# A change to a kernel

A Trainium2 kernel in raw Bass. Each change is traced through the code before it is run; then its result is given, and at the end why.

## The inputs

From the reference program:

~~~python
kernel_name = 'mk_seq_postln_d1_jaxref_r8_c61703'
_drawn_inputs = setup_inputs
def setup_inputs(seed: int=0):
    np.random.seed(seed)
    _w = jnp.asarray
    def _L0_attn_setup():
        import jax, jax.numpy as jnp
        import numpy as np
        D_MODEL = 256
        N_HEADS = 16
        HEAD_DIM = D_MODEL // N_HEADS
        ROPE_THETA = 10000.0
        BATCH = 2
        SEQ_LEN = 256
        def _apply_rope(x):
            S = x.shape[2]
            inv_freq = 1.0 / ROPE_THETA ** (jnp.arange(0, HEAD_DIM, 2, dtype=jnp.float32) / HEAD_DIM)
            t = jnp.arange(S, dtype=jnp.float32)
            freqs = jnp.outer(t, inv_freq)
            cos = jnp.cos(freqs)
            sin = jnp.sin(freqs)
            x1 = x[..., 0::2]
            x2 = x[..., 1::2]
            rot = jnp.stack([x1 * cos - x2 * sin, x1 * sin + x2 * cos], axis=-1)
            return rot.reshape(x.shape)
        key = jax.random.key(seed)
        ks = jax.random.split(key, 5)
        scale = 1.0 / np.sqrt(D_MODEL)
        x = jax.random.normal(ks[0], (BATCH, SEQ_LEN, D_MODEL), dtype=jnp.float32)
        Wq = jax.random.normal(ks[1], (D_MODEL, D_MODEL), dtype=jnp.float32) * scale
        Wk = jax.random.normal(ks[2], (D_MODEL, D_MODEL), dtype=jnp.float32) * scale
        Wv = jax.random.normal(ks[3], (D_MODEL, D_MODEL), dtype=jnp.float32) * scale
        Wo = jax.random.normal(ks[4], (D_MODEL, D_MODEL), dtype=jnp.float32) * scale
        return {'x': x, 'Wq': Wq, 'Wk': Wk, 'Wv': Wv, 'Wo': Wo}
    _L0_attn_in = _L0_attn_setup()
    def _L0_ffn_setup():
        import jax, jax.numpy as jnp
        import numpy as np
        def _sparsify_2to4(h):
            B, S, I = h.shape
            g = h.reshape(B, S, I // 4, 4)
            a = jnp.abs(g)
            _, idx = jax.lax.top_k(a, 2)
            pos = jnp.arange(4)
            mask = (pos == idx[..., 0:1]) | (pos == idx[..., 1:2])
            return (g * mask.astype(g.dtype)).reshape(B, S, I)
        key = jax.random.key(seed)
        k1, k2, k3, k4 = jax.random.split(key, 4)
        B, S, H, I = (4, 256, 256, 1024)
        x = jax.random.normal(k1, (B, S, H), dtype=jnp.float32)
        w_gate = jax.random.normal(k2, (H, I), dtype=jnp.float32) / np.sqrt(H)
        w_up = jax.random.normal(k3, (H, I), dtype=jnp.float32) / np.sqrt(H)
        w_down = jax.random.normal(k4, (I, H), dtype=jnp.float32) / np.sqrt(I)
        return {'x': x, 'w_gate': w_gate, 'w_up': w_up, 'w_down': w_down}
    _L0_ffn_in = _L0_ffn_setup()
    _d = {'L0_attn_x': _L0_attn_in['x'], 'L0_attn_Wq': _L0_attn_in['Wq'], 'L0_attn_Wk': _L0_attn_in['Wk'], 'L0_attn_Wv': _L0_attn_in['Wv'], 'L0_attn_Wo': _L0_attn_in['Wo'], 'L0_ffn_w_gate': _L0_ffn_in['w_gate'], 'L0_ffn_w_up': _L0_ffn_in['w_up'], 'L0_ffn_w_down': _L0_ffn_in['w_down']}
    _x0 = _d['L0_attn_x']
    _d['L0_attn_x'] = jax.random.normal(jax.random.fold_in(jax.random.key(seed), 1), (8, 512, 256), dtype=_x0.dtype)
    del _x0
    return _d
def setup_inputs(seed=0):
    import zlib
    import numpy as np
    out = dict(_drawn_inputs(seed))
    spreads = {}
    factors = {}
    for name, (base, spread) in spreads.items():
        noise = np.random.default_rng([zlib.crc32(name.encode()), seed]).standard_normal(out[name].shape)
        drawn = base * np.exp(spread * noise) if base else spread * noise
        out[name] = jnp.asarray(drawn.astype(out[name].dtype))
    for name, factor in factors.items():
        out[name] = (out[name] * factor).astype(out[name].dtype)
    return out
~~~

## The kernel

This version passes the check below. Parts that the changes do not touch are left out, as marked.

~~~python
import itertools
from contextlib import ExitStack
import concourse.bass as bass
from concourse import mybir
f32 = mybir.dt.float32
f32r = mybir.dt.float32r
bf16 = mybir.dt.bfloat16
ALU = mybir.AluOpType
ACT = mybir.ActivationFunctionType
AX = mybir.AxisListType
P = 128
B, S, D = 8, 512, 256
H, DH = 16, 16
I = 1024
NT = S // P
NC = D // P
HH = H // 2
EPS = 1e-5
# ... lines 19 to 21 left out
ROWS = 64
# ... lines 23 to 65 left out
TILE_AT = [(part, k, at) for (k, part), at in zip(itertools.product(range(8), range(2)),
# ... lines 67 to 96 left out
class Shared:
    def __init__(self, nc, ctx):
        def sb(name, shape, dt=f32):
            return ctx.enter_context(nc.sbuf_tensor(name, shape, dt))
        def sem(name):
            return ctx.enter_context(nc.semaphore(name))
# ... lines 103 to 111 left out
        self.y_sb = sb("y_sb", [P, NT, D])
# ... lines 113 to 115 left out
        self.xh = [sb(f"xh{i}", [P, NC, S], f32r) for i in range(2)]
        self.xl = [sb(f"xl{i}", [P, NC, S], f32r) for i in range(2)]
# ... lines 118 to 124 left out
        self.pv_ps = ctx.enter_context(nc.psum_tensor("pv_ps", [P, S], f32))
        self.mi_ps = [ctx.enter_context(nc.psum_tensor(f"mi_ps{i}", [P, S], f32)) for i in range(3)]
# ... lines 127 to 129 left out
        self.mag = [self.part_h[:].bitcast(f32), self.prob13[:]]
        halves = self.oT_sb0[:].rearrange("p g n -> p (g n)").bitcast(bf16).rearrange("p (a k n) -> p a k n", a=2, n=S)
        self.c_x, self.c_yz = halves[:, 0], halves[:, 1]
# ... lines 133 to 139 left out
        self.xt_l = sem("xt_l")
        self.g_done = sem("g_done")
        self.u_done = sem("u_done")
        self.silu_s = sem("silu_s")
        self.h_s = sem("h_s")
        self.mag_s = sem("mag_s")
        self.cmp_s = sem("cmp_s")
        self.hm_hs = sem("hm_hs")
        self.hm_ls = [sem(f"hm_ls{a}") for a in range(HALVES)]
# ... lines 149 to 154 left out
        down = [t[:].rearrange("p a n -> p (a n)") for t in (self.xT_sb, self.qk_raw)]
        return [gate, up, *down]
    def compare_firsts(self, a, tok):
        nc, m, cmp_s = self.nc, self.mag[a][:, :, tok], self.cmp_s
        nc.vector.tensor_tensor(self.c_x[:, 0:4:2, tok], m[:, 0:4:2], m[:, 1:4:2], ALU.is_ge).then_inc(cmp_s, 1)
        nc.vector.tensor_tensor(self.c_yz[:, 0:2, tok], m[:, 0:2], m[:, 2:4], ALU.is_ge).then_inc(cmp_s, 1)
    def compare_rest(self, dve, a, tok, base):
        nc, m, c_x, cmp_s = self.nc, self.mag[a][:, :, tok], self.c_x, self.cmp_s
        nc.vector.tensor_tensor(self.c_yz[:, 2:4, tok], m[:, 0:2], m[:, 3:1:-1], ALU.is_ge).then_inc(cmp_s, 1)
        dve.wait_ge(cmp_s, base + 1)
        nc.vector.tensor_scalar(c_x[:, 1, tok], c_x[:, 0, tok], 1.0, None, ALU.add).then_inc(cmp_s, 1)
        nc.vector.tensor_scalar(c_x[:, 3, tok], c_x[:, 2, tok], -1.0, 1.0, ALU.mult, ALU.add).then_inc(cmp_s, 1)
        dve.wait_ge(cmp_s, base + 4)
        nc.vector.tensor_scalar(c_x[:, 0, tok], c_x[:, 0, tok], -1.0, 2.0, ALU.mult, ALU.add).then_inc(cmp_s, 1)
    def count_and_keep(self, dve, tok, base):
        nc, c_x, c_yz, c_st, cmp_s = self.nc, self.c_x, self.c_yz, self.c_st, self.cmp_s
        dve.wait_ge(cmp_s, base + 3)
        nc.vector.tensor_tensor(c_st[:, 0:2, tok], c_yz[:, 0:2, tok], c_yz[:, 2:4, tok], ALU.add).then_inc(cmp_s, 1)
        nc.vector.tensor_tensor(c_st[:, 2:4, tok], c_yz[:, 0:2, tok], c_yz[:, 3:1:-1, tok], ALU.add).then_inc(cmp_s, 1)
        dve.wait_ge(cmp_s, base + 8)
        nc.vector.tensor_tensor(c_yz[:, 0:2, tok], c_st[:, 0:2, tok], c_x[:, 0:2, tok], ALU.is_ge).then_inc(cmp_s, 1)
        nc.vector.tensor_tensor(c_yz[:, 2:4, tok], c_x[:, 2:4, tok], c_st[:, 2:4, tok], ALU.is_ge).then_inc(cmp_s, 1)
    def compare(self, dve, b, a, q):
        nc, h, c_yz, cmp_s = self.nc, self.h[a], self.c_yz, self.cmp_s
        base = CMP * (HALVES * b + a)
        tok = slice(0, S)
        if q == 0:
            dve.wait_ge(self.mag_s, NK * b + 4 * a + 4)
            if not (isinstance(b, int) and b == 0 and a == 0):
                dve.wait_ge(cmp_s, base)
            self.compare_firsts(a, tok)
        elif q == 1:
            self.compare_rest(dve, a, tok, base)
        elif q == 2:
            self.count_and_keep(dve, tok, base)
        else:
            dve.wait_ge(cmp_s, base + 10)
            for r in range(2):
                nc.vector.tensor_tensor(h[:, 2 * r:2 * r + 2, :], h[:, 2 * r:2 * r + 2, :],
                                        c_yz[:, 2 * r:2 * r + 2, :], ALU.mult).then_inc(cmp_s, 1)
def attention_phase(nc, x, xT, wqkvT, woT, cos, sin, ffn_weights, q_parts, k_parts, x1, shared):
    ctx = ExitStack()
    with ctx:
        def sb(name, shape, dt=f32):
            return ctx.enter_context(nc.sbuf_tensor(name, shape, dt))
        def sem(name):
            return ctx.enter_context(nc.semaphore(name))
# ... lines 202 to 210 left out
        mhalf = sb("mhalf", [P, NT])
        low_row = sb("low_row", [P, 2])
        xT_sb = shared.xT_sb
        xh, xl = shared.xh, shared.xl
# ... lines 215 to 234 left out
        y_sb = shared.y_sb
        stats = sb("stats", [P, NT, 6])
        meanvar = sb("meanvar", [P, NT, 2])
        vare = sb("vare", [P, NT])
        rstd = sb("rstd", [P, NT])
        mrstd = sb("mrstd", [P, NT])
        mx_ps, ex_ps = shared.mx_ps, shared.ex_ps
        pv_ps, mi_ps = shared.pv_ps, shared.mi_ps
# ... lines 243 to 277 left out
        stat = sem("stat")
        mv = sem("mv")
        rs = sem("rs")
        ln = sem("ln")
# ... lines 282 to 364 left out
        def _(sp):
# ... lines 366 to 380 left out
            def spill_part(b, i):
                a, odd = divmod(i, 2)
                dst = (q_parts, k_parts)[a][b % 2]
                high, low = [DH * e + DH // 2 * odd for e in ((1, 0), (0, 1))[a]]
# ... lines 385 to 454 left out
        def _(pool):
# ... lines 456 to 462 left out
            for hp in range(2):
# ... lines 464 to 469 left out
                nc.gpsimd.affine_select(out=half_id[rows], in_=half_id[rows], compare_op=ALU.not_equal, fill=1.0,
                                        base=0, pattern=[[ROWS, 2], [-1, P]], channel_multiplier=1).then_inc(idb_s, 1)
# ... lines 472 to 537 left out
        def _(act):
# ... lines 539 to 547 left out
            def ev_qk(b, t):
# ... lines 549 to 555 left out
                nc.scalar.activation(qk_raw[:, t % 2, :], bank_of("QK", b, t)[:], ACT.Copy,
                                     scale=0.25 if b > 0 and t < 2 else 1.0).then_inc(evacuated("QK", b, t), 1)
# ... lines 558 to 603 left out
            def spill_first_high(i):
                a, odd = divmod(i, 2)
                high = DH * (1, 0)[a] + DH // 2 * odd
# ... lines 607 to 634 left out
            def apply_norm(b, u):
                act.wait_ge(rs, LN_PER * (b + 1))
                for t in (2 * u, 2 * u + 1):
                    nc.scalar.activation(y_sb[:, t, :], y_sb[:, t, :], ACT.Identity, bias=mrstd[:, t:t + 1],
                                         scale=rstd[:, t:t + 1]).then_inc(ln, 1)
# ... lines 640 to 684 left out
            for g in range(G_FROM, G_TO):
# ... lines 686 to 698 left out
                for n in last_at(g - 1, [at for _, _, at in TILE_AT]):
                    part, k, _ = TILE_AT[n]
# ... lines 701 to 718 left out
        def _(dve):
# ... lines 720 to 809 left out
            def split_ffn_weight(n):
                j, w, a = n // 4, n // 2 % 2, n % 2
                part, c = divmod(j, NC)
                pair = (shared.gate, shared.up)[w]
                high, low = [pair[:, i, c, 4 * a:4 * a + 4, :] for i in range(2)]
# ... lines 815 to 826 left out
                nc.vector.tensor_tensor(shared.x1l[i // NC][:, i % NC, :], bank_of("X", B - 1, i)[:],
                                        shared.x1h[i // NC][:, i % NC, :].bitcast(f32),
                                        ALU.subtract).then_inc(evacuated("X", B - 1, i), 1)
# ... lines 830 to 857 left out
            for g in range(G_FROM, G_TO):
# ... lines 859 to 884 left out
                for n in last_at(g - 1, [at for _, _, at in TILE_AT]):
                    part, k, _ = TILE_AT[n]
# ... lines 887 to 896 left out
        def _(pe):
# ... lines 898 to 902 left out
            def three_terms(out, lh, ll, rh, rl):
                terms = [(a, r, c) for c in range(NC) for a, r in ((lh, rh), (lh, rl), (ll, rh))]
# ... lines 905 to 907 left out
            def project_qk(b, t):
# ... lines 909 to 913 left out
                tok, par = slice(P * t, P * t + P), b % 2
# ... lines 915 to 923 left out
            def project_v(b, t):
# ... lines 925 to 927 left out
                tok, par = slice(P * t, P * t + P), b % 2
# ... lines 929 to 968 left out
            def output_product(b, u):
# ... lines 970 to 975 left out
                for v in range(2):
                    tok = slice(P * (2 * u + v), P * (2 * u + v) + P)
# ... lines 978 to 980 left out
            def max_masks(b, f):
# ... lines 982 to 985 left out
                first, step = {Q3: (3, 1), Q02: (0, 3), Q1: (1, 2)}[kind]
# ... lines 987 to 1071 left out
            def first_tile(part, k):
# ... lines 1073 to 1083 left out
                terms = [(hl, x, c) for c in range(NC) for hl, x in ((0, shared.x1h), (0, shared.x1l), (1, shared.x1h))]
# ... lines 1085 to 1088 left out
            def other(op, b, i):
# ... lines 1090 to 1101 left out
                elif op == "X":
# ... lines 1103 to 1119 left out
            for g in range(G_FROM, G_TO):
                b, f = divmod(g - FILL_AT, SLOTS)
# ... lines 1122 to 1126 left out
                for j in range(NG):
                    if (b := batch_at(g, 5 * j + PV_FIRST_AT)) is not None:
                        pv_first(b, j)
                    if (b := batch_at(g, 5 * j + PV_REST_AT)) is not None:
                        pv_rest(b, j)
                for op, b, i in misc_at(g):
                    other(op, b, i)
                for n in last_at(g, [at for _, _, at in TILE_AT]):
                    part, k, _ = TILE_AT[n]
                    first_tile(part, k)
NK = I // P
HALVES = NK // 4
CMP = 12
HIGHS = 2 * HALVES
LN_STEPS = 4
# ... lines 1142 to 1147 stand in the diff
        def sb(name, shape, dt=f32):
            return ctx.enter_context(nc.sbuf_tensor(name, shape, dt))
        def sem(name):
            return ctx.enter_context(nc.semaphore(name))
        def ps(name, shape):
            return ctx.enter_context(nc.psum_tensor(name, shape, f32))
        wg_h, wg_l, wu_h, wu_l = [pair[:, part] for pair in (shared.gate, shared.up) for part in range(2)]
        wd_h, wd_l = [sb(n, [P, NK, D], f32r) for n in ("wd_h", "wd_l")]
        ident = shared.ident
        xr = shared.xr()
        xh, xl = shared.x1h, shared.x1l
        h = shared.h
        g_sb = sb("g_sb", [P, 2, S])
        y_sb = [shared.xT_sb[:].rearrange("p c (t d) -> p (c t) d", d=D), shared.y_sb[:]]
        mhalf = sb("mhalf2", [P, NT])
        vare = sb("vare2", [P, NT])
        mag = shared.mag
        hm_h = [shared.hm_h0, sb("hm_h1", [P, NK, S], f32r)]
        hm_l = [shared.hm_l0, sb("hm_l1", [P, NK, S], f32r)]
        stats = sb("stats2", [P, NT, 6])
        meanvar = [sb(f"meanvar2_{i}", [P, NT, 2]) for i in range(2)]
# ... lines 1169 to 1175 stand in the diff
        const_s = sem("f_const")
        xr_in = shared.xr_in
        y_in = sem("y_in")
        xt_done = shared.xt_done
        xt_h = shared.xt_h
        xt_l = shared.xt_l
        g_done = shared.g_done
        u_done = shared.u_done
        silu_s = shared.silu_s
        h_s = shared.h_s
        mag_s = shared.mag_s
        cmp_s = shared.cmp_s
        hm_hs = shared.hm_hs
        hm_ls = shared.hm_ls
        x1_res, x1_stat, x1_mv, x1_rs, x1_ln = [sem(f"f_x1_{n}") for n in ("res", "stat", "mv", "rs", "ln")]
        d_done = sem("d_done")
        res = sem("f_res")
        stat = sem("f_stat")
        mv = sem("f_mv")
# ... lines 1195 to 1206 stand in the diff
            def load_xr(b):
                sp.wait_ge(xt_done, NC * b)
                sp.dma_start(xr, x1[b].rearrange("(t p) d -> p t d", p=P)).then_inc(xr_in, 16)
            def load_y(b, par):
                sp.dma_start(y_sb[par], x1[b].rearrange("(t p) d -> p t d", p=P)).then_inc(y_in, 16)
            def iteration(b, par, X=True, Dn=True):
                if Dn and not (isinstance(b, int) and b == B - 1):
                    sp.wait_ge(y_in, 16 * (b + 1))
                    load_y(b + 1, 1 - par)
# ... lines 1216 to 1228 stand in the diff
            sp.wait_ge(x1_ln, NT)
            sp.dma_start(x1[B - 1].rearrange("(t p) d -> p t d", p=P), shared.y_sb[:]).then_inc(shared.x1_out, 16)
            sp.wait_ge(shared.x1_out, 16 * B)
            with sp.Fori(0, 2) as i:
# ... lines 1233 to 1240 stand in the diff
            pool.wait_ge(const_s, 1)
            def low_hm(b, par):
                pool.wait_ge(hm_hs, HIGHS * b + 2)
                nc.gpsimd.tensor_tensor(hm_l[par][:, 0:4, :], h[0][:], hm_h[par][:, 0:4, :].bitcast(f32),
                                        ALU.subtract).then_inc(hm_ls[0], 1)
            def deviation(b, par):
                wait_apart(pool, spare_pool, mv, NT * (b + 1))
                nc.gpsimd.tensor_scalar(vare[:], meanvar[par][:, :, 1], EPS, None, ALU.add).then_inc(rs, 1)
                wait_apart(pool, spare_pool, rs, LN_STEPS * b + 1)
                nc.gpsimd.tensor_tensor(rstd[par][:], vare[:], mhalf[:], ALU.pow).then_inc(rs, 1)
                wait_apart(pool, spare_pool, rs, LN_STEPS * b + 2)
                nc.gpsimd.tensor_tensor(mrstd[par][:], meanvar[par][:, :, 0], rstd[par][:], ALU.mult).then_inc(rs, 1)
                wait_apart(pool, spare_pool, rs, LN_STEPS * b + 3)
                nc.gpsimd.tensor_scalar(mrstd[par][:], mrstd[par][:], -1.0, None, ALU.mult).then_inc(rs, 1)
            pool.wait_ge(x1_mv, NT)
            nc.gpsimd.tensor_scalar(vare[:], meanvar[1][:, :, 1], EPS, None, ALU.add).then_inc(x1_rs, 1)
            pool.wait_ge(x1_rs, 1)
            nc.gpsimd.tensor_tensor(rstd[1][:], vare[:], mhalf[:], ALU.pow).then_inc(x1_rs, 1)
            pool.wait_ge(x1_rs, 2)
            nc.gpsimd.tensor_tensor(mrstd[1][:], meanvar[1][:, :, 0], rstd[1][:], ALU.mult).then_inc(x1_rs, 1)
            pool.wait_ge(x1_rs, 3)
            nc.gpsimd.tensor_scalar(mrstd[1][:], mrstd[1][:], -1.0, None, ALU.mult).then_inc(x1_rs, 1)
            with pool.Fori(0, 3) as i:
                low_hm(2 * i + 1, 1)
# ... lines 1265 to 1273 stand in the diff
            def high_down(a):
                nc.scalar.activation(wd_h[:, 4 * a:4 * a + 4, :].rearrange("p k d -> p (k d)"), raw[2 + a],
                                     ACT.Copy).then_inc(w_high, 1)
            def high_x(b, c, par):
                act.wait_ge(xt_done, NC * b + c + 1)
                nc.scalar.activation(xh[par][:, c, :], x_ps[:], ACT.Copy).then_inc(xt_h, 1)
            def silu(b, k):
                act.wait_ge(g_done, NK * b + k + 1)
                if not (isinstance(b, int) and b == 0 and k < 2):
                    act.wait_ge(h_s, NK * b + k - 1)
                nc.scalar.activation(g_sb[:, k % 2, :], g_ps[k % 2], ACT.Silu).then_inc(silu_s, 1)
            def magnitude(b, k):
                a = k // 4
                act.wait_ge(h_s, NK * b + k + 1)
                if k % 4 == 0 and not (isinstance(b, int) and b == 0):
                    act.wait_ge(cmp_s, CMP * (HALVES * (b - 1) + a) + 3)
                nc.scalar.activation(mag[a][:, k % 4, :], h[a][:, k % 4, :], ACT.Abs).then_inc(mag_s, 1)
            def high_hm(b, a, par):
                for r in range(2):
# ... lines 1293 to 1303 stand in the diff
                    nc.scalar.activation(y_sb[par][:, t, :], y_sb[par][:, t, :], ACT.Identity, bias=mrstd[par][:, t:t + 1],
                                         scale=rstd[par][:, t:t + 1]).then_inc(ln, 1)
            def apply_last_norm():
                y = shared.y_sb
                act.wait_ge(x1_rs, 4)
                for t in range(NT):
                    nc.scalar.activation(y[:, t, :], y[:, t, :], ACT.Identity, bias=mrstd[1][:, t:t + 1],
                                         scale=rstd[1][:, t:t + 1]).then_inc(x1_ln, 1)
            def iteration(b, par, G=True, X=True, Dn=True, norm=True):
                if G:
                    for k in range(NK):
                        silu(b + 1, k)
                        if k > 0:
                            magnitude(b + 1, k - 1)
                        if not norm and k in (1, 2):
                            high_down(k - 1)
                        if not norm and k == 6:
                            apply_last_norm()
                        if norm and k == 2:
                            apply_norm(b - 1, 1 - par)
                        if X and k in XT_AFTER:
                            high_x(b + 2, XT_AFTER[k], par)
                        if k == 3 and Dn:
                            high_hm(b, 1, par)
# ... lines 1328 to 1344 stand in the diff
            def last_residual():
                y = shared.y_sb
                dve.wait_ge(shared.x_in, 16 * B)
                for u in range(2):
                    half = y[:, 2 * u:2 * u + 2, :]
                    nc.vector.tensor_tensor(half, last_wo[u][:].rearrange("p (t d) -> p t d", t=2), half,
                                            ALU.add).then_inc(x1_res, 1)
                for t in range(NT):
                    dve.wait_ge(x1_res, t // 2 + 1)
                    nc.vector.bn_stats(stats[:, t, :], y[:, t, :]).then_inc(x1_stat, 1)
                for t in range(NT):
                    dve.wait_ge(x1_stat, t + 1)
                    nc.vector.bn_aggr(meanvar[1][:, t, :], stats[:, t, :]).then_inc(x1_mv, 1)
            def low_down(a):
                dve.wait_ge(w_high, 1 + a)
                nc.vector.tensor_tensor(wd_l[:, 4 * a:4 * a + 4, :].rearrange("p k d -> p (k d)"), raw[2 + a],
                                        wd_h[:, 4 * a:4 * a + 4, :].rearrange("p k d -> p (k d)").bitcast(f32),
                                        ALU.subtract).then_inc(w_low, 1)
            def low_x(b, c, par):
                dve.wait_ge(xt_h, NC * b + c + 1)
                nc.vector.tensor_tensor(xl[par][:, c, :], x_ps[:], xh[par][:, c, :].bitcast(f32),
                                        ALU.subtract).then_inc(xt_l, 1)
            def product(b, k):
                dve.wait_ge(silu_s, NK * b + k + 1)
                dve.wait_ge(u_done, NK * b + k + 1)
                if k % 4 == 0 and not (isinstance(b, int) and b == 0):
# ... lines 1371 to 1392 stand in the diff
                    dve.wait_ge(hm_hs, HIGHS * b + 3 + r)
                    nc.vector.tensor_tensor(hm_l[par][:, k:k + 2, :], h[1][:, 2 * r:2 * r + 2, :],
                                            hm_h[par][:, k:k + 2, :].bitcast(f32), ALU.subtract).then_inc(hm_ls[1], 1)
            def residual(b, t, par):
# ... lines 1397 to 1403 stand in the diff
            def mean_and_variance(b, par):
                for n in range(NT):
                    wait_apart(dve, spare_dve, stat, NT * b + n + 1)
                    nc.vector.bn_aggr(meanvar[par][:, n, :], stats[:, n, :]).then_inc(mv, 1)
            def residual_and_statistics(b, t, par):
                residual(b, t, par)
                if t:
                    statistics(b, t - 1, par)
# ... lines 1412 to 1421 stand in the diff
                        if k == 4 and Dn:
                            low_hm(b, par)
                        product(b + 1, k)
                        if isinstance(b, int) and b == 0 and k in (1, 2):
                            low_down(k - 1)
                        if isinstance(b, int) and b == 0 and k == 3:
                            last_residual()
                        if X and k in XT_AFTER:
                            low_x(b + 2, XT_AFTER[k], par)
                        if k < 3 and Dn:
                            shared.compare(dve, b, 1, k + 1)
                        if k >= 4:
                            shared.compare(dve, b + 1, 0, k - 4)
# ... lines 1435 to 1458 stand in the diff
                first = isinstance(b, int) and b == 0 and k < 2
                if k == 0:
                    pe.wait_ge(xt_l, NC * (b + 1))
                for dst, wh, wl, read, inc in ((g_ps, wg_h, wg_l, silu_s, g_done), (u_ps, wu_h, wu_l, h_s, u_done)):
                    if not first:
                        pe.wait_ge(read, NK * b + k - 1)
                    n = 0
                    for c in range(NC):
                        for w, xx in ((wh, xh), (wh, xl), (wl, xh)):
                            last = nc.tensor.matmul(dst[k % 2], w[:, c, k, :], xx[par][:, c, :],
# ... lines 1469 to 1497 stand in the diff
                    pe.wait_ge(w_low, 2)
                    for a in range(HALVES):
                        pe.wait_ge(hm_ls[a], (1 + a) * (b + 1))
                if t >= 2:
                    pe.wait_ge(res, NT * b + t - 1)
                tok = slice(P * t, P * t + P)
                n = 0
                for k in range(NK):
                    for hm, w in ((hm_h, wd_h), (hm_h, wd_l), (hm_l, wd_h)):
                        last = nc.tensor.matmul(d_ps[t % 2][:, 0:D], hm[par][:, k, tok], w[:, k, :],
                                                start=n == 0, stop=n == 3 * NK - 1)
                        n += 1
                last.then_inc(d_done, 1)
            def transpose_x(b, c):
                if c == 0:
                    pe.wait_ge(xr_in, 16 * (b + 1))
                pe.wait_ge(xt_l, NC * b + c)
                for t in range(NT):
                    last = nc.tensor.transpose(x_ps[:, P * t:P * t + P], xr[:, t, P * c:P * c + P], ident[:])
                last.then_inc(xt_done, 1)
            def iteration(b, par, G=True, X=True, Dn=True):
                if G:
                    for k in range(NK):
                        project(b + 1, k, 1 - par)
                        if X and k in XT_AFTER:
                            transpose_x(b + 2, XT_AFTER[k])
# ... lines 1524 to 1536 stand in the diff
    x1 = nc.dram_tensor("x1", (B, S, D), f32, kind="Internal").ap()
    gate, up = [w.rearrange("(c p) i -> p c i", p=P) for w in (wg, wu)]
    down = wd.rearrange("(a p j) d -> a p (j d)", a=HALVES, j=4)
    with ExitStack() as ctx:
        shared = Shared(nc, ctx)
        attention_phase(nc, x, xT, wqkvT, woT, cos, sin, [gate, up, *(down[a] for a in range(HALVES))],
                        q_parts, k_parts, x1, shared)
        ffn_phase(nc, x1, out, shared)
def kernel(**inputs):
# ... lines 1546 to 1567 left out
    out = nc.dram_tensor("out", (B, S, D), f32, kind="ExternalOutput").ap()
# ... lines 1569 to 1571 left out
~~~

## The check

Each version is built for the chip and then run in the instruction-level simulator with its race detector on. The run must end, and the outputs must be finite and agree with the reference within bounds. A version can fail by a data race, a semaphore race, a deadlock, NaN or inf, wrong values, a read of memory that it has not written, or a refusal by the build. The simulator fills memory that was never written with NaN and refuses most reads of bytes that still belong to an earlier tile.

## Change 1, to the kernel above

~~~diff
--- before.py
+++ after.py
@@ -1142,6 +1142,13 @@
 LAST_CMP = 11
 DOWN_AFTER = {5: (0,), 6: (1,), 7: (2, 3)}
 XT_AFTER = {1: 0, 5: 1}
+HALF = S // 2
+LAST_STEPS = [(u, 4 * a + j) for a in range(HALVES) for u in range(2) for j in range(4)]
+LAST_COMPARE_AFTER = {8: (0, 0), 9: (0, 1), 10: (1, 0), 11: (1, 1), 13: (2, 0), 14: (2, 1)}
+LEFT_COMPARE_AFTER = {0: 1, 2: 2, 4: 3}
+LEFT_HIGH_AFTER, LEFT_LOW_AFTER = 6, 7
+LEFT_DOWN_AFTER = {10: (0,), 12: (1,), 15: (2, 3)}
+LEFT_RESIDUAL_AFTER = {12: 0, 14: 1}
 def ffn_phase(nc, x1, out, shared):
     ctx = ExitStack()
     with ctx:
@@ -1169,7 +1176,7 @@
         rstd = [sb(f"rstd2_{i}", [P, NT]) for i in range(2)]
         mrstd = [sb(f"mrstd{i}", [P, NT]) for i in range(2)]
         g_ps, u_ps = [[banks[:, i, :] for banks in (shared.mx_ps, shared.ex_ps)] for i in range(2)]
-        d_ps, x_ps = shared.mi_ps[0:2], shared.pv_ps
+        d_ps, x_ps, e_ps = shared.mi_ps[0:2], shared.pv_ps, shared.mi_ps[2]
         last_wo = [shared.mi_ps[USES["Wo", B - 1, u][0]] for u in range(2)]
         w_high = sem("f_w_high")
         w_low = sem("f_w_low")
@@ -1195,12 +1202,13 @@
         rs = sem("f_rs")
         ln = sem("f_ln")
         y_out = sem("y_out")
+        last_g, last_u, last_silu, last_h, last_mag, last_high, last_low0, last_low1, last_down, last_res, last_stat, last_mv, last_rs, last_ln = [
+            sem(f"last_{n}") for n in ("g", "u", "silu", "h", "mag", "high", "low0", "low1", "down", "res", "stat", "mv", "rs", "ln")]
         ln_dve = sem("f_ln_dve")
         spare_pool, spare_dve, spare_sp = sem("f_spare_pool"), sem("f_spare_dve"), sem("f_spare_sp")
-        def down_bank(b, t):
-            if isinstance(b, int) and b == B - 1:
-                return (g_ps[0], g_ps[1], u_ps[0], u_ps[1])[t]
-            return d_ps[t % 2][:]
+        def last_down_bank(t):
+            return (e_ps[:, 0:D], e_ps[:, D:], g_ps[0][:, 0:D], g_ps[1][:, 0:D])[t]
+        last_meanvar, last_rstd, last_mrstd = meanvar[1], rstd[1], mrstd[1]
         block = ctx.enter_context(nc.Block())
         @block.sync
         def _(sp):
@@ -1216,13 +1224,17 @@
                 if X:
                     load_xr(b + 3)
                 if Dn:
-                    if isinstance(b, int) and b == B - 1:
-                        sp.wait_ge(ln, NT * b + 2)
-                        sp.wait_ge(ln_dve, 2)
-                    else:
-                        sp.wait_ge(ln, NT * (b + 1))
+                    sp.wait_ge(ln, NT * (b + 1))
                     sp.dma_start(out[b].rearrange("(t p) d -> p t d", p=P), y_sb[par]).then_inc(y_out, 16)
                     wait_apart(sp, spare_sp, y_out, 16 * (b + 1))
+            def store_last():
+                for u in range(2):
+                    sp.wait_ge(last_ln, 2 if u == 0 else 3)
+                    if u:
+                        sp.wait_ge(ln_dve, 1)
+                    sp.dma_start(out[B - 1, HALF * u:HALF * u + HALF].rearrange("(t p) d -> p t d", p=P),
+                                 y_sb[1][:, 2 * u:2 * u + 2, :]).then_inc(y_out, 16)
+                sp.wait_ge(y_out, 16 * (B + 1))
             load_xr(2)
             sp.wait_ge(w_low, 2)
             load_y(0, 0)
@@ -1233,8 +1245,9 @@
                 iteration(2 * i, 0)
                 iteration(2 * i + 1, 1)
             iteration(4, 0)
-            for b in range(5, B):
+            for b in range(5, B - 1):
                 iteration(b, b % 2, X=False)
+            store_last()
         @block.gpsimd
         def _(pool):
             nc.gpsimd.memset(mhalf[:], -0.5).then_inc(const_s, 1)
@@ -1265,9 +1278,23 @@
                 deviation(2 * i, 0)
                 low_hm(2 * i + 2, 0)
                 deviation(2 * i + 1, 1)
-            low_hm(7, 1)
+            for u in range(2):
+                tok = slice(HALF * u, HALF * u + HALF)
+                pool.wait_ge(last_high, u + 1)
+                nc.gpsimd.tensor_tensor(hm_l[1][:, 0:4, tok], h[0][:, :, tok], hm_h[1][:, 0:4, tok].bitcast(f32),
+                                        ALU.subtract).then_inc(last_low0, 1)
             deviation(6, 0)
-            deviation(7, 1)
+            for u in range(2):
+                tiles = slice(2 * u, 2 * u + 2)
+                pool.wait_ge(last_mv, 2 * u + 2)
+                nc.gpsimd.tensor_scalar(vare[:, tiles], last_meanvar[:, tiles, 1], EPS, None, ALU.add).then_inc(last_rs, 1)
+                pool.wait_ge(last_rs, LN_STEPS * u + 1)
+                nc.gpsimd.tensor_tensor(last_rstd[:, tiles], vare[:, tiles], mhalf[:, tiles], ALU.pow).then_inc(last_rs, 1)
+                pool.wait_ge(last_rs, LN_STEPS * u + 2)
+                nc.gpsimd.tensor_tensor(last_mrstd[:, tiles], last_meanvar[:, tiles, 0], last_rstd[:, tiles],
+                                        ALU.mult).then_inc(last_rs, 1)
+                pool.wait_ge(last_rs, LN_STEPS * u + 3)
+                nc.gpsimd.tensor_scalar(last_mrstd[:, tiles], last_mrstd[:, tiles], -1.0, None, ALU.mult).then_inc(last_rs, 1)
         @block.scalar
         def _(act):
             raw = shared.raw_weights()
@@ -1293,11 +1320,47 @@
                     act.wait_ge(cmp_s, CMP * (HALVES * b + a) + 11 + r)
                     nc.scalar.activation(hm_h[par][:, 4 * a + 2 * r:4 * a + 2 * r + 2, :], h[a][:, 2 * r:2 * r + 2, :],
                                          ACT.Copy).then_inc(hm_hs, 1)
-            def last_high_hm(b, par):
-                for u in range(2):
-                    tok = slice(D * u, D * u + D)
-                    act.wait_ge(cmp_s, CMP * (HALVES * b + 1) + LAST_CMP * (u + 1))
-                    nc.scalar.activation(hm_h[par][:, 4:NK, tok], h[1][:, :, tok], ACT.Copy).then_inc(hm_hs, 1)
+            def last_tile(n):
+                act.wait_ge(last_g, n + 1)
+                if n < 2:
+                    act.wait_ge(h_s, NK * (B - 1) + n - 1)
+                else:
+                    act.wait_ge(last_h, n - 1)
+                nc.scalar.activation(g_sb[:, n % 2, 0:HALF], g_ps[n % 2][:, 0:HALF], ACT.Silu).then_inc(last_silu, 1)
+            def last_magnitude(n):
+                u, k = LAST_STEPS[n]
+                a, tok = k // 4, slice(HALF * u, HALF * u + HALF)
+                act.wait_ge(last_h, n + 1)
+                if u == 0 and k % 4 == 0:
+                    act.wait_ge(cmp_s, CMP * (HALVES * (B - 2) + a) + 3)
+                nc.scalar.activation(mag[a][:, k % 4, tok], h[a][:, k % 4, tok], ACT.Abs).then_inc(last_mag, 1)
+            def last_high_hm(i):
+                a, u = divmod(i, 2)
+                tok = slice(HALF * u, HALF * u + HALF)
+                act.wait_ge(cmp_s, CMP * HALVES * (B - 1) + LAST_CMP * (i + 1))
+                nc.scalar.activation(hm_h[1][:, 4 * a:4 * a + 4, tok], h[a][:, :, tok], ACT.Copy).then_inc(last_high, 1)
+            def last_apply_norm(u, tiles):
+                act.wait_ge(last_rs, LN_STEPS * (u + 1))
+                for t in tiles:
+                    nc.scalar.activation(y_sb[1][:, t, :], y_sb[1][:, t, :], ACT.Identity, bias=last_mrstd[:, t:t + 1],
+                                         scale=last_rstd[:, t:t + 1]).then_inc(last_ln, 1)
+            def last_batch():
+                for n in range(2 * NK):
+                    last_tile(n)
+                    if n > 0:
+                        last_magnitude(n - 1)
+                    if n == 4:
+                        apply_norm(5, 1)
+                    if n == LEFT_HIGH_AFTER:
+                        high_hm(B - 2, 1, 0)
+                    for i in range(3):
+                        if n - 1 in LAST_COMPARE_AFTER and LAST_COMPARE_AFTER[n - 1] == (i, 1):
+                            last_high_hm(i)
+                last_magnitude(2 * NK - 1)
+                last_high_hm(3)
+                last_apply_norm(0, (0, 1))
+                apply_norm(B - 2, 0)
+                last_apply_norm(1, (2,))
             def apply_norm(b, par, tiles=range(NT)):
                 act.wait_ge(rs, LN_STEPS * (b + 1))
                 for t in tiles:
@@ -1328,17 +1391,12 @@
                         if k == 7:
                             magnitude(b + 1, 7)
                             high_hm(b + 1, 0, 1 - par)
-                else:
-                    last_high_hm(b, par)
-                    apply_norm(b - 1, 1 - par)
             iteration(0, 0, norm=False)
             with act.Fori(0, 2) as i:
                 iteration(2 * i + 1, 1)
                 iteration(2 * i + 2, 0)
             iteration(5, 1)
-            iteration(6, 0, X=False)
-            iteration(7, 1, G=False, X=False)
-            apply_norm(7, 1, range(0, NT, 2))
+            last_batch()
         @block.vector
         def _(dve):
             raw = shared.raw_weights()
@@ -1371,22 +1429,49 @@
                     dve.wait_ge(hm_ls[k // 4], (1 + k // 4) * b)
                 nc.vector.tensor_tensor(h[k // 4][:, k % 4, :], u_ps[k % 2], g_sb[:, k % 2, :],
                                         ALU.mult).then_inc(h_s, 1)
-            def last_compare(b, u):
-                base = CMP * (HALVES * b + 1) + LAST_CMP * u
-                tok = slice(D * u, D * u + D)
-                if u == 0:
-                    dve.wait_ge(mag_s, NK * (b + 1))
-                dve.wait_ge(cmp_s, base)
-                shared.compare_firsts(1, tok)
-                shared.compare_rest(dve, 1, tok, base)
-                shared.count_and_keep(dve, tok, base)
-                dve.wait_ge(cmp_s, base + 10)
-                nc.vector.tensor_tensor(h[1][:, :, tok], h[1][:, :, tok], shared.c_yz[:, :, tok], ALU.mult).then_inc(cmp_s, 1)
-            def last_low_hm(b, par, u):
-                tok = slice(D * u, D * u + D)
-                dve.wait_ge(hm_hs, HIGHS * b + 3 + u)
-                nc.vector.tensor_tensor(hm_l[par][:, 4:NK, tok], h[1][:, :, tok],
-                                        hm_h[par][:, 4:NK, tok].bitcast(f32), ALU.subtract).then_inc(hm_ls[1], 1)
+            def last_product(n):
+                u, k = LAST_STEPS[n]
+                a, tok = k // 4, slice(HALF * u, HALF * u + HALF)
+                dve.wait_ge(last_silu, n + 1)
+                dve.wait_ge(last_u, n + 1)
+                if u == 0 and k % 4 == 0:
+                    dve.wait_ge(hm_ls[a], (1 + a) * (B - 1))
+                nc.vector.tensor_tensor(h[a][:, k % 4, tok], u_ps[n % 2][:, 0:HALF], g_sb[:, n % 2, 0:HALF],
+                                        ALU.mult).then_inc(last_h, 1)
+            def last_compare(i, part):
+                a, u = divmod(i, 2)
+                base = CMP * HALVES * (B - 1) + LAST_CMP * i
+                tok = slice(HALF * u, HALF * u + HALF)
+                if part == 0:
+                    dve.wait_ge(last_mag, 4 * (i + 1))
+                    dve.wait_ge(cmp_s, base)
+                    shared.compare_firsts(a, tok)
+                    shared.compare_rest(dve, a, tok, base)
+                else:
+                    shared.count_and_keep(dve, tok, base)
+                    dve.wait_ge(cmp_s, base + 10)
+                    nc.vector.tensor_tensor(h[a][:, :, tok], h[a][:, :, tok], shared.c_yz[:, :, tok],
+                                            ALU.mult).then_inc(cmp_s, 1)
+            def last_low_hm(i):
+                a, u = divmod(i, 2)
+                tok = slice(HALF * u, HALF * u + HALF)
+                dve.wait_ge(last_high, i + 1)
+                nc.vector.tensor_tensor(hm_l[1][:, 4 * a:4 * a + 4, tok], h[a][:, :, tok],
+                                        hm_h[1][:, 4 * a:4 * a + 4, tok].bitcast(f32),
+                                        ALU.subtract).then_inc(last_low1, 1)
+            def last_residual_and_statistics(u):
+                for t in (2 * u, 2 * u + 1):
+                    dve.wait_ge(last_down, max(t + 1, 2))
+                    if t == 0:
+                        dve.wait_ge(y_in, 16 * B)
+                    nc.vector.tensor_tensor(y_sb[1][:, t, :], last_down_bank(t), y_sb[1][:, t, :],
+                                            ALU.add).then_inc(last_res, 1)
+                for t in (2 * u, 2 * u + 1):
+                    dve.wait_ge(last_res, t + 1)
+                    nc.vector.bn_stats(stats[:, t, :], y_sb[1][:, t, :]).then_inc(last_stat, 1)
+                for t in (2 * u, 2 * u + 1):
+                    dve.wait_ge(last_stat, t + 1)
+                    nc.vector.bn_aggr(last_meanvar[:, t, :], stats[:, t, :]).then_inc(last_mv, 1)
             def low_hm(b, par):
                 for r in range(2):
                     k = 4 + 2 * r
@@ -1397,7 +1482,7 @@
                 dve.wait_ge(d_done, NT * b + t + 1)
                 if t == 0:
                     dve.wait_ge(y_in, 16 * (b + 1))
-                nc.vector.tensor_tensor(y_sb[par][:, t, :], down_bank(b, t)[:, 0:D], y_sb[par][:, t, :], ALU.add).then_inc(res, 1)
+                nc.vector.tensor_tensor(y_sb[par][:, t, :], d_ps[t % 2][:, 0:D], y_sb[par][:, t, :], ALU.add).then_inc(res, 1)
             def statistics(b, t, par):
                 dve.wait_ge(res, NT * b + t + 1)
                 nc.vector.bn_stats(stats[:, t, :], y_sb[par][:, t, :]).then_inc(stat, 1)
@@ -1412,10 +1497,30 @@
                 if t == NT - 1:
                     statistics(b, t, par)
                     mean_and_variance(b, par)
-            def last_apply_norm(b, par, t):
-                dve.wait_ge(rs, LN_STEPS * b + 2)
-                nc.vector.tensor_scalar(y_sb[par][:, t, :], y_sb[par][:, t, :], meanvar[par][:, t, 0:1],
-                                        rstd[par][:, t:t + 1], ALU.subtract, ALU.mult).then_inc(ln_dve, 1)
+            def last_apply_norm(t):
+                dve.wait_ge(last_rs, LN_STEPS + 2)
+                nc.vector.tensor_scalar(y_sb[1][:, t, :], y_sb[1][:, t, :], last_meanvar[:, t, 0:1],
+                                        last_rstd[:, t:t + 1], ALU.subtract, ALU.mult).then_inc(ln_dve, 1)
+            def last_batch():
+                for n in range(2 * NK):
+                    if n == LEFT_LOW_AFTER:
+                        low_hm(B - 2, 0)
+                    last_product(n)
+                    if n in LEFT_COMPARE_AFTER:
+                        shared.compare(dve, B - 2, 1, LEFT_COMPARE_AFTER[n])
+                    if n in LAST_COMPARE_AFTER:
+                        last_compare(*LAST_COMPARE_AFTER[n])
+                    if n in LEFT_RESIDUAL_AFTER:
+                        residual_and_statistics(B - 2, LEFT_RESIDUAL_AFTER[n], 0)
+                for part in range(2):
+                    last_compare(3, part)
+                last_low_hm(2)
+                last_low_hm(3)
+                for t in (2, 3):
+                    residual_and_statistics(B - 2, t, 0)
+                for u in range(2):
+                    last_residual_and_statistics(u)
+                last_apply_norm(3)
             def iteration(b, par, G=True, X=True, Dn=True):
                 if G:
                     for k in range(NK):
@@ -1435,24 +1540,13 @@
                         if Dn and k in DOWN_AFTER:
                             for t in DOWN_AFTER[k]:
                                 residual_and_statistics(b, t, par)
-                    if not (isinstance(b, int) and b + 1 == B - 1):
-                        shared.compare(dve, b + 1, 1, 0)
-                else:
-                    last_compare(b, 0)
-                    last_compare(b, 1)
-                    for u in range(2):
-                        last_low_hm(b, par, u)
-                    for t in range(NT):
-                        residual_and_statistics(b, t, par)
-                    for t in range(1, NT, 2):
-                        last_apply_norm(b, par, t)
+                    shared.compare(dve, b + 1, 1, 0)
             iteration(0, 0)
             with dve.Fori(0, 2) as i:
                 iteration(2 * i + 1, 1)
                 iteration(2 * i + 2, 0)
             iteration(5, 1)
-            iteration(6, 0, X=False)
-            iteration(7, 1, G=False, X=False)
+            last_batch()
         @block.tensor
         def _(pe):
             def project(b, k, par):
@@ -1469,29 +1563,45 @@
                                                     start=n == 0, stop=n == 3 * NC - 1)
                             n += 1
                     last.then_inc(inc, 1)
-            def down_last(b, par):
-                def terms(tiles, ks, pairs, first=False, last=False):
-                    for t in tiles:
-                        tok = slice(P * t, P * t + P)
-                        todo = [(hm, w, k) for k in ks for hm, w in pairs]
-                        for n, (hm, w, k) in enumerate(todo):
-                            product = nc.tensor.matmul(down_bank(b, t)[:, 0:D], hm[par][:, k, tok], w[:, k, :],
-                                                       start=first and n == 0, stop=last and n == len(todo) - 1)
-                        if last:
-                            product.then_inc(d_done, 1)
-                high = ((hm_h, wd_h), (hm_h, wd_l))
-                low = ((hm_l, wd_h),)
-                pe.wait_ge(h_s, NK * (b + 1))
-                pe.wait_ge(hm_hs, HIGHS * b + 2)
-                terms(range(NT), range(4), high, first=True)
-                pe.wait_ge(hm_ls[0], b + 1)
-                terms(range(NT), range(4), low)
-                for u in range(2):
-                    tiles = (2 * u, 2 * u + 1)
-                    pe.wait_ge(hm_hs, HIGHS * b + 3 + u)
-                    terms(tiles, range(4, NK), high)
-                    pe.wait_ge(hm_ls[1], 2 * b + 1 + u)
-                    terms(tiles, range(4, NK), low, last=True)
+            def project_last(n):
+                u, k = LAST_STEPS[n]
+                tok = slice(HALF * u, HALF * u + HALF)
+                if n == 0:
+                    pe.wait_ge(xt_l, NC * B)
+                for dst, wh, wl, batch_read, read, inc in ((g_ps, wg_h, wg_l, silu_s, last_silu, last_g),
+                                                           (u_ps, wu_h, wu_l, h_s, last_h, last_u)):
+                    if n < 2:
+                        pe.wait_ge(batch_read, NK * (B - 1) + n - 1)
+                    else:
+                        pe.wait_ge(read, n - 1)
+                    terms = [(w, xx, c) for c in range(NC) for w, xx in ((wh, xh), (wh, xl), (wl, xh))]
+                    for m, (w, xx, c) in enumerate(terms):
+                        last = nc.tensor.matmul(dst[n % 2][:, 0:HALF], w[:, c, k, :], xx[1][:, c, tok], start=m == 0,
+                                                stop=m == len(terms) - 1)
+                    last.then_inc(inc, 1)
+            def down_last(t):
+                tok, u = slice(P * t, P * t + P), t // 2
+                todo = []
+                for a in range(HALVES):
+                    todo += [(hm_h, w, k, ("high", a)) for k in range(4 * a, 4 * a + 4) for w in (wd_h, wd_l)]
+                    todo += [(hm_l, wd_h, k, ("low", a)) for k in range(4 * a, 4 * a + 4)]
+                for n, (hm, w, k, (what, a)) in enumerate(todo):
+                    if k == 4 * a and (what == "low" or w is wd_h):
+                        if what == "high":
+                            pe.wait_ge(last_high, 2 * a + u + 1)
+                        else:
+                            pe.wait_ge((last_low0, last_low1)[a], u + 1)
+                    last = nc.tensor.matmul(last_down_bank(t), hm[1][:, k, tok], w[:, k, :], start=n == 0,
+                                            stop=n == len(todo) - 1)
+                last.then_inc(last_down, 1)
+            def last_batch():
+                for n in range(2 * NK):
+                    project_last(n)
+                    for t in LEFT_DOWN_AFTER.get(n, ()):
+                        down(B - 2, t, 0)
+                pe.wait_ge(last_silu, 2 * NK)
+                for t in range(NT):
+                    down_last(t)
             def down(b, t, par):
                 if t == 0:
                     pe.wait_ge(x1_res, 2)
@@ -1524,13 +1634,10 @@
                         if Dn and k in DOWN_AFTER:
                             for t in DOWN_AFTER[k]:
                                 down(b, t, par)
-                else:
-                    down_last(b, par)
             with pe.Fori(0, 3) as i:
                 iteration(2 * i, 0)
                 iteration(2 * i + 1, 1)
-            iteration(6, 0, X=False)
-            iteration(7, 1, G=False, X=False)
+            last_batch()
 def build(nc, x, xT, wqkvT, woT, wg, wu, wd, cos, sin, out):
     q_parts = nc.dram_tensor("q_parts", (2, H, 2 * DH, S), f32, kind="Internal").ap()
     k_parts = nc.dram_tensor("k_parts", (2, H, 2 * DH, S), f32, kind="Internal").ap()
~~~

### Trace

1. Hunks in order.
- Constants: HALF=256, LAST_STEPS, and the `*_AFTER` maps.
- `e_ps = mi_ps[2]`.
- Fourteen `last_*` semaphores; `down_bank` becomes `last_down_bank`; aliases onto meanvar[1], rstd[1], mrstd[1].
- SP: plain `ln` wait, `store_last`, loop to B-2.
- Pool: batch 7 lows and deviations by token half.
- ACT: `last_tile`, `last_magnitude`, `last_high_hm`, `last_apply_norm`, `last_batch`.
- DVE: `last_product`, `last_compare`, `last_low_hm`, `last_residual_and_statistics`, `last_batch`; the compare at the end of an iteration is now unconditional.
- PE: `project_last`, `down_last`, `last_batch`; iterations 6 and 7 are gone everywhere.

2. LAST_STEPS. n=0..3 is u0 k0..3, n=4..7 is u1 k0..3, n=8..11 is u0 k4..7, n=12..15 is u1 k4..7. So group i=n//4 equals 2a+u, as in `a, u = divmod(i, 2)`. All 16 (u,k) pairs occur once.

3. PE entry. The loop ends at batch index 5, having projected batch 6 and transposed batch 7 into parity 1. n=0 waits xt_l 16; low_x for batch 7 runs in DVE iteration(5), giving 2*8=16. At n=0 it also waits silu_s and h_s at 55, at n=1 56; batches 0..6 give exactly 56. n=2 waits last_silu 1 and last_h 1, which are tile 0's readers of bank 0. n=15 waits 14, tile 13. Each bank's rewrite follows its reader. The output `[:, 0:HALF]` stays in one bank, and ACT or DVE reads the other parity's bank.

4. ACT `last_tile`. g_sb[n%2] is rewritten after h_s 55/56, then last_h n-1: the product that read the slot. Does DVE ever wait for a silu behind it? last_product(n) waits last_silu n+1, and last_tile(n) needs only product n-2. No cycle.

5. h rewrites. n=0 waits hm_ls[0] ≥ 7, from Pool low_hm(6,0) at i=2, inside the loop. n=8 waits hm_ls[1] ≥ 14, from DVE low_hm(6,0) at n=7. That one waits hm_hs 27 and 28, from ACT high_hm(6,1,0) at n=6, which waits cmp_s 167 and 168 from DVE compare q=3 at n=4. ACT at n=6 first needs last_h 6, products 0..5, all issued before DVE n=7. The chain moves forward. n=4 and n=12 write the other token half, covered by the waits at n=0 and n=8.

6. mag rewrites. n=0 waits cmp_s 12*12+3=147, n=8 waits 159. The readers of mag are the first three increments of each compare. 159 comes from q=1 at DVE n=0. Closed for both halves by one wait each.

7. cmp_s count. Batches 0..6 give 14*12=168. last_compare base = 12*2*7+11*i = 168+11i. Its increments: 2 firsts, 4 rest, 4 in count_and_keep, 1 multiply: 11 = LAST_CMP. Inner waits base+1, +3, +8, +10 each name their producer; +4 names the earlier reader of `c_x[:, 0]`, which the next instruction rewrites. Split parts share c_x, c_yz, c_st; could another compare come in between? Order is (0,0),(0,1),(1,0),(1,1),(2,0),(2,1), then i=3 after the loop, and the left compare ends at n=4. No overlap.

8. last_mag waits: i=0 wants 4 at DVE n=8, i=1 wants 8 at n=10, i=2 wants 12 at n=13. ACT's magnitude(11) runs in its n=12 turn before last_high_hm(1), which waits on DVE n=11. i=3 wants 16: magnitude(15) follows last_high_hm(2), met by DVE n=14. Nothing circular.

9. hm_h[1] overwrites. last_high_hm(0) runs in ACT turn 10. Did PE finish down(5), the old reader? apply_norm(5,1) at n=4 waits rs 24, hence mv 24, hence d_done for batch 5. ScalarE is strict FIFO per the Trainium skill's TensorE page, so the write comes later. Pool's and DVE's hm_l[1] writes follow last_high, so they inherit it.

10. Leftover down(6). PE n=10 waits hm_ls[0] 7 and hm_ls[1] 14: both reached. d_ps[0] and d_ps[1] were last read by residual(5,2/3), in DVE order before last_product(0), and PE has already waited last_h 9. At n=15 down(6,2) and (6,3) wait res 25 and 26, from residual(6,0) at DVE n=12 and residual(6,1) at n=14, which wait d_done 25 (PE n=10) and 26 (PE n=12). Fine.

11. `down_last`. Waits for a tile of half u: last_high u+1, last_low0 u+1, last_high 3+u, last_low1 u+1. Producers: last_high i+1 from ACT, last_low0 from Pool, last_low1 from DVE i=2,3. Each matches its half. Per tile 16+8 = 24 matmuls, the same three terms over eight k.

12. PSUM banks in `down_last`. Tiles 0 and 1 share mi_ps[2]. Tile 1's start clears bits of the whole bank but not data, as the Trainium skill's PSUM page says; tile 0's group has stopped, so nothing later accumulates there. Could DVE read tile 0 while PE writes tile 1 in that bank? `last_down, max(t + 1, 2)` holds it. Tiles 2 and 3 go to g_ps[0]=mx_ps[:,0] and g_ps[1]=ex_ps[:,0]; `pe.wait_ge(last_silu, 2 * NK)` puts all readers before. DVE reading tile 2 against PE tile 3 is two banks. Previous content of mi_ps[2] may be last_wo; down's x1_res 2 wait precedes on PE.

13. Statistics and constants. Residual tiles wait y_in 128: SP iteration(6) issues load_y(7,1) before its ln wait and after out(5)'s y_out 96. meanvar[1] is overwritten after last_low0, which Pool issues after deviation(5), whose third step, the last meanvar reader, was waited. rstd[1]/mrstd[1] were read by apply_norm(5) in ACT turn 4, before last_high. The stats buffer: bn_aggr(6) precedes DVE residuals whose last_res is waited.

14. Pool tail: deviation(6) waits mv 28, then last_mv 2 and 4. Its vare reader is complete (rs+2 waited). last_rs runs 1..4, 5..8; waits 1,2,3,5,6,7 agree. ACT waits 4 and 8; DVE's `LN_STEPS + 2`=6 is rstd for u=1. DVE normalises tile 3 with mean and rstd, ACT tiles 0, 1, 2. Operands are disjoint columns.

15. ACT tail: last_apply_norm(0) needs last_rs 4, Pool after deviation(6), which needs DVE residuals 6,2 and 6,3, issued after last_low_hm(3), after last_high_hm(3). ACT has already issued that. apply_norm(6) gives ln 28; SP then stores batch 6, then `store_last` waits last_ln 2, then 3 with ln_dve 1. y_out ends at 112+32=144=16*9, a wait on the full sum, so two stores in flight cannot meet it early.

16. Operands: Pool touches SBUF only; DVE takes one PSUM input each time. No SBUF growth. Functions called before their textual definition (down, apply_norm) are closures bound by call time. Whether `HALF` is used in omitted lines cannot be seen. Fourteen more semaphores look harmless.

17. Weighing: no fault found. Riskiest new access is the shared e_ps bank, closed by `dve.wait_ge(last_down, max(t + 1, 2))`; next is g_ps reuse, closed by the last_silu 16 wait. The forecast is that the version passes.

Verdict before the run: it passes the check (chance of passing: 88 in 100).

### Result

The version passed the check.

## Why change 1 passed

A near version failed with a data race:

~~~text
PsumBankConflict: PSUM bank conflict (core 0): DVE READ(mi_ps2) and the earlier PE WRITE(mi_ps2) both use PSUM bank 7, partitions 0-31, and nothing orders them: the earlier instruction is PE instruction #4736 and engine DVE is only synchronized with PE instructions through #4712.
Prior Instruction I-9479 :  PE Matmult out=[dt.float32@mi_ps2_set+256:[[512, 128], [1, 256]]] in=[dt.float32r@wd_h_set+1792:[[2048, 128], [1, 256]], dt.float32r@hm_l1_set+3712:[[4096, 128], [1, 128]]] start_tensor_calc=False stop_tensor_calc=True tile_size=(128, 128) tile_position=(0, 0)  update:S[last_down]++1
[cut]
~~~

From that version to this one:

~~~diff
--- before.py
+++ after.py
@@ -1462,5 +1462,5 @@
             def last_residual_and_statistics(u):
                 for t in (2 * u, 2 * u + 1):
-                    dve.wait_ge(last_down, t + 1)
+                    dve.wait_ge(last_down, max(t + 1, 2))
                     if t == 0:
                         dve.wait_ge(y_in, 16 * B)
~~~

The place most likely to break is the bank that two output tiles share. `last_down_bank` gives tiles 0 and 1 the slices `e_ps[:, 0:D]` and `e_ps[:, D:]` of `mi_ps[2]`, so DVE's read of tile 0 and PE's matmuls for tile 1 use one bank, though different columns. The line that keeps them apart is `dve.wait_ge(last_down, max(t + 1, 2))`: for t=0 it waits for 2, which is tile 1's last matmul.

The near version had `dve.wait_ge(last_down, t + 1)`, so the read of tile 0 waited only for 1. Its message names a DVE read of mi_ps2 against a PE write at offset `+256`, which is tile 1's half, with `stop_tensor_calc=True` and `S[last_down]++1`: the last matmul of tile 1. DVE was synchronized through #4712 and the write is #4736, which is 24 instructions later, exactly one tile's 24 matmuls.

The rule comes from the message and from the Trainium skill's PSUM page, which agree: two engines on one bank and quadrant must be ordered, even at disjoint columns. Tiles 2 and 3 have a bank each, `g_ps[0]` and `g_ps[1]`, so t+1 is enough for them; `pe.wait_ge(last_silu, 2 * NK)` orders PE after the last Silu reads there.

On a chip. No chip run of this version is shown, and a pass in the simulator leaves that open.

The trace in hindsight. The forecast was right. Step 12 decided it: it names the shared bank and `max(t + 1, 2)`, which the near version's message confirms. One clause of step 1 is false: "iterations 6 and 7 are gone everywhere". PE, ACT and DVE no longer run either, but SP still runs iteration(6) through `for b in range(5, B - 1)`, as the same step's "loop to B-2" says and as step 13 relies on. The verdict does not rest on that clause. Step 16 left the unseen use of `HALF` open, and step 12 guessed at `last_wo`; the pass settles both for the simulator.

To carry over. When a change packs two matmul outputs into one PSUM bank and quadrant, check that the reader of the first waits for the last matmul of the second, or that PE waits for that read before it starts the second, since disjoint columns do not separate two engines in a bank.
